# A change to a kernel

A Trainium2 kernel in raw Bass. Each change is traced through the code before it is run; then its result is given, and at the end why.

## The inputs

The reference program's inputs, by name, type and shape:

~~~text
L0_attn_h_t: float32 [1, 2048, 128]
L0_attn_W_DQ: float32 [128, 32]
L0_attn_b_DQ: float32 [32]
L0_attn_W_UQ: float32 [32, 1024]
L0_attn_b_UQ: float32 [1024]
L0_attn_W_DKV: float32 [128, 32]
L0_attn_b_DKV: float32 [32]
L0_attn_W_UK: float32 [32, 1024]
L0_attn_b_UK: float32 [1024]
L0_attn_W_UV: float32 [32, 1024]
L0_attn_b_UV: float32 [1024]
L0_attn_W_QR: float32 [32, 256]
L0_attn_b_QR: float32 [256]
L0_attn_W_KR: float32 [128, 32]
L0_attn_b_KR: float32 [32]
L0_attn_W_O: float32 [1024, 128]
L0_attn_b_O: float32 [128]
L0_ffn_gate_w: float32 [8, 128]
L0_ffn_down_w: float32 [8, 64, 128]
L0_ffn_down_b: float32 [8, 64]
L0_ffn_up_w: float32 [8, 128, 64]
L0_ffn_up_b: float32 [8, 128]
L1_attn_W_emb: float32 [2048, 128]
L1_attn_W_anchor: float32 [64, 64]
L1_attn_W_out: float32 [128, 1024]
L1_attn_b_out: float32 [128]
L1_ffn_w_gate: float32 [128, 8]
L1_ffn_w_g: float32 [8, 128, 176]
L1_ffn_w_u: float32 [8, 128, 176]
L1_ffn_w_d: float32 [8, 176, 128]
~~~

## The kernel

This version passes the check below. Parts that the changes do not touch are left out, as marked.

~~~python
from contextlib import ExitStack
import concourse.bass as bass
from concourse import mybir
ALU = mybir.AluOpType
ACT = mybir.ActivationFunctionType
AX = mybir.AxisListType
F32 = mybir.dt.float32
F32R = mybir.dt.float32r
U32 = mybir.dt.uint32
P = 128
BLK = 512
TPB = BLK // P
EPS = 1e-5
def build_kernel(nc, d, out):
    S, D = d["L0_attn_h_t"].shape[1:]
    NT = S // P
    NB = S // BLK
    C = d["L0_attn_W_DQ"].shape[1]
    H = d["L0_attn_W_QR"].shape[1] // C
    DK = d["L0_attn_W_UQ"].shape[1] // H
# ... lines 21 to 23 left out
    assert D == P and DK == P and NT == 16 and H == 8 and C == 32
    ctx = ExitStack()
    with ctx:
        def sb(name, shape, dt=F32):
            return ctx.enter_context(nc.sbuf_tensor(name, shape, dt))
        def sem(name):
            return ctx.enter_context(nc.semaphore(name))
        ps = ctx.enter_context(nc.psum_tensor("ps", [P, 8, BLK], F32))
        X = sb("X", [P, NT, D])
        ident = sb("ident", [P, P])
# ... lines 34 to 61 left out
        ld_l0, ld_l1a, ld_l1f = sem("ld_l0"), sem("ld_l1a"), sem("ld_l1f")
        attn = ctx.enter_context(ExitStack())
        def sb(name, shape, dt=F32, stack=attn):
            return stack.enter_context(nc.sbuf_tensor(name, shape, dt))
        SH, ONE0, ONE1 = 3 * C, 3 * C + 1, 3 * C + 3
        KBUF = 3
        wa_hi = sb("wa_hi", [P, H, P], F32R)
        wa_lo = sb("wa_lo", [P, H, P], F32R)
        kcol = sb("kcol", [P, H])
        kcol_m = sb("kcol_m", [P, H])
        unit = sb("unit", [P, 8])
        kk = sb("kk", [P, S], F32R)
        key = sb("key", [P, KBUF, S], F32R)
        q_rows = sb("q_rows", [P, NB, BLK], F32R)
        q_cols = sb("q_cols", [P, NB, BLK], F32R)
# ... lines 77 to 84 stand in the diff
        def sb(name, shape, dt=F32, stack=folding):
            return stack.enter_context(nc.sbuf_tensor(name, shape, dt))
        w_kk = sb("w_kk", [P, P])
        w_cq = sb("w_cq", [P, P])
        b_kk = sb("b_kk", [P, 2])
        b_v = sb("b_v", [P, C])
        uq = sb("uq", [C1, H * DK])
        uk = sb("uk", [C1, H * DK])
        uv = sb("uv", [C1, H * DK])
        qr = sb("qr", [C1, H, C])
        w_o = sb("w_o", [P, H, D])
        b_o = sb("b_o", [1, D])
        uqT = sb("uqT", [P, H, P])
        ukT = sb("ukT", [P, H, P])
        ukb = sb("ukb", [P, H])
        uvT = sb("uvT", [P, H, C1])
        qr_at = sb("qr_at", [C1, H, P])
        place = sb("place", [C1, P])
        hn = sb("hn", [P, NT, D])
        hT = sb("hT", [P, NB, BLK])
        ld_x = [sem(f"ld_x{b}") for b in range(NB)]
# ... lines 106 to 112 stand in the diff
        s_a_ps, s_wah, s_wal, s_kb_ps, s_kb = sem("s_a_ps"), sem("s_wah"), sem("s_wal"), sem("s_kb_ps"), sem("s_kb")
        s_bias, s_bkm = sem("s_bias"), sem("s_bkm")
        s_kk_ps, s_cq_ps, s_val_ps = sem("s_kk_ps"), sem("s_cq_ps"), sem("s_val_ps")
        s_kkh, s_cqh, s_kk, s_cq, s_val, s_qcol = sem("s_kkh"), sem("s_cqh"), sem("s_kk"), sem("s_cq"), sem("s_val"), sem("s_qcol")
        s_g_ps, s_g, s_gb = sem("s_g_ps"), sem("s_g"), sem("s_gb")
        with nc.Block() as block:
            @block.sync
            def _(sp):
                x_v = d["L0_attn_h_t"].rearrange("a (t p) d -> p (a t) d", p=P)
                def row(name):
                    return d[name].rearrange("(a n) -> a n", a=1)
                for b in range(NB):
                    sp.dma_start(X[:, b * TPB:(b + 1) * TPB, :], x_v[:, b * TPB:(b + 1) * TPB, :]).then_inc(ld_x[b], 16)
                for t, name in ((uq, "UQ"), (uk, "UK"), (uv, "UV")):
                    sp.dma_start(t[0:C, :], d[f"L0_attn_W_{name}"]).then_inc(ld_w, 16)
                    sp.dma_start(t[C:C1, :], row(f"L0_attn_b_{name}")).then_inc(ld_w, 16)
                sp.wait_ge(ld_p, 16 * N_LD_P)
                sp.wait_ge(ld_w, 16 * N_LD_W)
                for r in (0, BN):
                    sp.dma_start(down0[r:r + BN, :, :], d["L0_ffn_down_w"].rearrange("e c d -> c e d")).then_inc(ld_l0, 16)
                    with nc.allow_non_contiguous_dma("8 x 64 words"):
                        sp.dma_start(down0_b[r:r + BN, :], d["L0_ffn_down_b"].rearrange("e c -> c e")).then_inc(ld_l0, 16)
                sp.dma_start(gate0[:, :], d["L0_ffn_gate_w"]).then_inc(ld_l0, 16)
                sp.dma_start(up0[:, :, :], d["L0_ffn_up_w"].rearrange("e d c -> d e c")).then_inc(ld_l0, 16)
                sp.dma_start(up0_b[:, :], d["L0_ffn_up_b"]).then_inc(ld_l0, 16)
                sp.dma_start(emb[:, :, :], d["L1_attn_W_emb"].rearrange("(t p) d -> p t d", p=P)).then_inc(ld_l1a, 16)
                sp.dma_start(anchor[:, :], d["L1_attn_W_anchor"]).then_inc(ld_l1a, 16)
                sp.dma_start(w_out[:, :], d["L1_attn_W_out"]).then_inc(ld_l1a, 16)
                sp.dma_start(b_out[:, :], d["L1_attn_b_out"].rearrange("(a n) -> a n", a=1).to_broadcast([P, D])).then_inc(ld_l1a, 16)
            @block.scalar
            def _(act):
                def load(dst, src, signal):
                    act.dma_start(dst, src).then_inc(signal, 16)
                def row(name):
# ... lines 147 to 154 left out
                load(w_cq[:, 0:SH].rearrange("p (a c) -> p a c", a=3), d["L0_attn_W_DQ"].unsqueeze(1).to_broadcast([P, 3, C]), ld_p)
                load(qr[0:C, :, :], d["L0_attn_W_QR"].rearrange("c (h r) -> c h r", h=H), ld_w)
                load(qr[C:C1, :, :], d["L0_attn_b_QR"].rearrange("(a h r) -> a h r", a=1, h=H), ld_w)
# ... lines 158 to 160 left out
                for r in range(0, SH, C):
                    load(unit[r:r + C, B_CQ:B_CQ + 1], col("L0_attn_b_DQ"), ld_p)
                load(b_v[:, :], row("L0_attn_b_DKV").to_broadcast([P, C]), ld_p)
                load(w_o[:, :, :], d["L0_attn_W_O"].rearrange("(h k) n -> k h n", h=H), ld_w)
                load(b_o[:, :], row("L0_attn_b_O"), ld_w)
                def rows_T(b):
                    act.wait_ge(s_hT_ps, b + 1)
                    act.copy(hT[:, b, :], ps[:, b, :]).then_inc(s_hT, 1)
                def weights_T(j):
                    act.wait_ge(s_wT_ps, j + 1)
                    t_ps = ps[:, 4 + j, 0:H * C1].rearrange("p (h c) -> p h c", h=H)
                    if j == 0:
                        for x in range(3):
                            act.copy(uqT[:, :, x * C:(x + 1) * C], t_ps[:, :, 0:C])
                        act.copy(uqT[:, :, ONE0:ONE1], t_ps[:, :, C:C1].to_broadcast([P, H, 2])).then_inc(s_wT, 1)
                    elif j == 1:
                        for x in range(2):
                            act.copy(ukT[:, :, 2 * x * C:(2 * x + 1) * C], t_ps[:, :, 0:C])
                        act.copy(ukb[:, :].unsqueeze(2), t_ps[:, :, C:C1]).then_inc(s_wT, 1)
                    else:
                        act.copy(uvT[:, :, :], t_ps).then_inc(s_wT, 1)
                act.wait_ge(s_zero, 3)
                act.wait_ge(s_const, 3)
                for x in range(3):
                    act.copy(place[:, x * C:(x + 1) * C], ident[0:C1, 0:C])
                for x in range(2):
                    last = act.copy(place[:, ONE0 + x:ONE0 + x + 1], ident[0:C1, C:C1])
# ... lines 188 to 190 left out
                for x in range(2):
                    last = act.copy(qr_at[:, :, C + 2 * x * C:2 * C + 2 * x * C], qr[:, :, :])
# ... lines 193 to 199 left out
                for m in range(2):
                    act.wait_ge(s_a_ps, m + 1)
                    act.copy(wa_hi[:, 4 * m:4 * (m + 1), :], ps[:, 7 - 3 * m, :].rearrange("p (h c) -> p h c", h=4)).then_inc(s_wah, 1)
                act.wait_ge(s_bias, 1)
                act.wait_ge(s_bkm, 1)
                for b in range(NB):
# ... lines 206 to 210 left out
                    act.activation(q_rows[:, b, :], ps[:, b % 2, :], ACT.Identity, bias=unit[:, B_CQM:B_CQM + 1],
                                   scale=unit[:, M_CQ:M_CQ + 1]).then_inc(s_cqh, 1)
                act.wait_ge(s_g_ps, 1)
                for m in range(2):
                    act.copy(proj[0:3 * C, 4 * m:4 * (m + 1), 0:D],
                             ps[0:3 * C, 4 + m, :].rearrange("p (h n) -> p h n", h=4)).then_inc(s_g, 1)
                act.wait_ge(s_g_ps, 3)
                act.copy(g_bias[:, :], ps[:, 1, 0:D]).then_inc(s_g, 1)
            @block.gpsimd
            def _(pool):
                done = [0]
                def step(ins):
                    ins.then_inc(s_const, 1)
                    done[0] += 1
                    pool.wait_ge(s_const, done[0])
# ... lines 226 to 236 left out
                step(pool.memset(ident[:, :], 0.0))
                step(pool.affine_select(out=ident[:, :], in_=ident[:, :], compare_op=ALU.not_equal, fill=1.0, base=0,
# ... lines 239 to 243 left out
                one_at(E_SH, SH)
                one_at(E_ONE, ONE0)
                one_at(E_ONE, ONE0 + 1)
                rstd_of(2)
                one_at(M_KEY, ONE0 + 1)
                step(pool.memset(unit[C:2 * C, M_KEY:M_KEY + 1], 1.0))
                step(pool.memset(unit[2 * C:3 * C, M_CQ:M_CQ + 1], 1.0))
                step(pool.memset(unit[2 * C:P, M_KK:M_KK + 1], 1.0))
                rstd_of(3)
                pool.tensor_copy(unit[SH:P, B_CQ:B_CQ + 1], unit[SH:P, E_ONE:E_ONE + 1]).then_inc(s_unit, 1)
                pool.wait_ge(s_unit, 1)
# ... lines 255 to 271 stand in the diff
                    dve.wait_ge(ld_x[b], 16)
                    for i in range(TPB):
                        dve.bn_stats(stats[:, b % 2, i, :], X[:, TPB * b + i, :]).then_inc(s_st, 1)
                    for i in range(TPB):
                        dve.wait_ge(s_st, TPB * b + i + 1)
                        dve.bn_aggr(mv[:, b % 2, i, :], stats[:, b % 2, i, :]).then_inc(s_mv, 1)
                def norm(b):
                    dve.wait_ge(s_rstd, b + 1)
                    for i in range(TPB):
                        dve.tensor_scalar(hn[:, TPB * b + i, :], X[:, TPB * b + i, :], mv[:, b % 2, i, 0:1],
# ... lines 282 to 284 left out
                dve.memset(w_cq[:, SH:P], 0.0).then_inc(s_zero, 1)
                dve.memset(uqT[:, :, :], 0.0).then_inc(s_zero, 1)
                dve.memset(ukT[:, :, :], 0.0).then_inc(s_zero, 1)
# ... lines 288 to 299 left out
                dve.tensor_scalar(kcol[:, :], ps[:, 5, 0:H], unit[:, E_SH:E_SH + 1], None, ALU.add).then_inc(s_kb, 1)
                dve.wait_ge(s_kb, 1)
                dve.tensor_scalar(kcol_m[:, :], kcol[:, :], unit[:, M_KEY:M_KEY + 1], None, ALU.mult).then_inc(s_kb, 1)
                for b in range(NB):
# ... lines 304 to 308 left out
                    dve.scalar_tensor_tensor(out=q_rows[:, b, :], in0=ps[:, b % 2, :], scalar=unit[:, B_CQ:B_CQ + 1],
                                             in1=q_rows[:, b, :].bitcast(F32), op0=ALU.add, op1=ALU.subtract).then_inc(s_cq, 1)
# ... lines 311 to 315 left out
            @block.tensor
            def _(pe):
                def rows_T(b):
                    pe.wait_ge(s_hn, TPB * (b + 1))
                    for i in range(TPB):
                        last = pe.transpose(ps[:, b, i * P:(i + 1) * P], hn[:, TPB * b + i, :], ident[:, :])
                    last.then_inc(s_hT_ps, 1)
                def weights_T(j, w):
                    for h in range(H):
                        last = pe.transpose(ps[:, 4 + j, h * C1:(h + 1) * C1], w[:, h * DK:(h + 1) * DK], ident[0:C1, 0:C1])
# ... lines 326 to 343 left out
                pe.wait_ge(s_const, 2)
# ... lines 345 to 355 left out
                for h in range(H):
# ... lines 357 to 360 left out
                pe.wait_ge(s_zero, 3)
# ... lines 362 to 368 left out
                for h in range(H):
# ... lines 370 to 374 left out
                for h in range(H):
                    last = pe.matmul(ps[0:1, 0, 0:D], uvT[:, h, C:C1], w_o[:, h, :], start=(h == 0), stop=(h == H - 1))
                last.then_inc(s_g_ps, 1)
                pe.wait_ge(s_gb, 1)
                pe.wait_ge(s_const, 12)
                pe.matmul(ps[:, 1, 0:D], ones_row[:, :], g_b[:, :], start=True, stop=True).then_inc(s_g_ps, 1)
        folding.close()
        def sb(name, shape, dt=F32):
            return attn.enter_context(nc.sbuf_tensor(name, shape, dt))
        RING = NT
        prob = sb("prob", [P, RING, BLK])
        part = sb("part", [P, 2, 3, BLK])
        mx = sb("mx", [P, 2, TPB, 2])
        u_sb = sb("u_sb", [P, 2, BLK])
        rden = sb("rden", [P, 2, 2, 2])
        CPB = NT // 2
# ... lines 391 to 404 stand in the diff
            return 3 + 2 * x
        CHUNK_PAIR = (0, 1, 0, 1, 1, 0, 1, 1)
# ... lines 407 to 412 stand in the diff
                    xb = X[:, TPB * b:TPB * (b + 1), :]
                    return pool.tensor_tensor(xb, xb, g_bias[:, :].unsqueeze(1).to_broadcast([P, TPB, D]), ALU.add)
                def spread_row(r, rows):
                    v = spread_f[r:r + rows, :, :]
                    return pool.affine_select(out=v, in_=v, compare_op=ALU.is_equal, fill=0.0, base=0,
                                              pattern=[[-1, E], [0, M1]], channel_multiplier=1)
# ... lines 419 to 449 left out
                for m in range(2 * NBLK):
# ... lines 451 to 454 left out
            @block.tensor
            def _(pe):
                def chunks_read(count):
                    pe.wait_ge(s_mrd, min(count, NCHUNK))
                def keys(e, x):
                    h, b = e // NB, e % NB
                    cols = kk[:, b * BLK:(b + 1) * BLK]
                    pe.matmul(ps[:, pair(x), :], wa_hi[:, h, :], cols, start=True, stop=False)
                    pe.matmul(ps[:, pair(x), :], wa_lo[:, h, :], cols, start=False, stop=True).then_inc(s_kps, 1)
                def rows(lin):
                    n, c = lin // CPB, lin % CPB
                    h, k = n // NB, n % NB
                    i, half = c // 2, c % 2
                    if n % NB == 0 and c == 0:
                        pe.wait_ge(s_key, NB * (h + 1))
                    for j in range(2):
                        c0 = (2 * half + j) * BLK
# ... lines 472 to 487 stand in the diff
                              start=True, stop=True).then_inc(s_sc, 1)
                def output(n, x):
                    pe.wait_ge(s_usb, n + 1)
                    for i in range(TPB):
                        last = pe.matmul(ps[:, pair(x) + i // 2, (i % 2) * DW:(i % 2 + 1) * DW], u_sb[:, n % 2, i * P:(i + 1) * P],
                                         proj[:, n // NB, :], start=True, stop=True)
                    last.then_inc(s_ops, 1)
                def weighted(m):
                    n = m // 2
                    first, final = m % 2 == 0, m % 2 == 1
                    if first and n >= 1:
                        pe.wait_ge(s_usb, n)
                    pe.wait_ge(s_exp, BATCH * (m + 1))
                    for x in range(BATCH):
                        at = BATCH * m + x
                        group = slice(C * (x % 3), C * (x % 3 + 1))
                        last = pe.matmul(ps[group, U, :], val[:, at % NT, :], prob[:, at % RING, :],
                                         start=(first and x < 3), stop=(final and x >= 5))
                        if x % 3 == 2 or x == BATCH - 1:
                            y = x // 3
                            pe.wait_ge(s_sum, 5 * m + (2, 4, 5)[y])
                            last = pe.matmul(ps[SH:P, U, :], ones_v[:, :], part[:, m % 2, y, :], start=(first and y == 0),
                                             stop=(final and y == 2))
                    last.then_inc(s_pv, 1)
                for e in range(KLEAD):
                    if e >= 2:
                        pe.wait_ge(s_key, e - 1)
                    keys(e, e % 2)
                pe.wait_ge(s_key, KLEAD)
                for lin in range(LEAD):
# ... lines 518 to 526 stand in the diff
                        scores(n, 2 * slot)
                        if slot == 4:
# ... lines 529 to 543 stand in the diff
                            chunks_read(lin if slot in (4, 7) else lin - 2 if slot == 5 else lin - 1)
                            rows(lin)
                        scores(n, 2 * slot + 1)
                        if slot == 1 and n >= 1:
                            weighted(2 * n - 1)
                        if slot == 5:
                            weighted(2 * n)
                weighted(2 * NBLK - 1)
                pe.wait_ge(s_acc, NBLK - 1)
                output(NBLK - 1, 0)
            @block.scalar
            def _(act):
                def keys_hi(e, x):
                    h, b = e // NB, e % NB
# ... lines 558 to 571 stand in the diff
                    if g >= RING:
                        act.wait_ge(s_pv, (g - RING) // BATCH + 1)
# ... lines 574 to 589 stand in the diff
            def _(dve):
                def keys_lo(e, x):
                    h, b = e // NB, e % NB
                    part_of = key[:, h % KBUF, b * BLK:(b + 1) * BLK]
                    dve.wait_ge(s_kh, e + 1)
                    dve.scalar_tensor_tensor(out=part_of, in0=ps[:, pair(x), :], scalar=kcol[:, h:h + 1], in1=part_of.bitcast(F32),
                                             op0=ALU.add, op1=ALU.subtract).then_inc(s_key, 1)
                def chunk_max(lin):
                    n, c = lin // CPB, lin % CPB
                    at = pair(chunk_pair(lin))
                    dve.wait_ge(s_mps, lin + 1)
                    dve.tensor_reduce(mx[:, n % 2, c // 2, c % 2:c % 2 + 1], ps[:, at:at + 2, :], AX.XY, ALU.max).then_inc(s_mrd, 1)
# ... lines 602 to 609 stand in the diff
                    if n < NB:
                        dve.wait_ge(s_aside, k + 1)
                    dve.reciprocal(rden[:, n % 2, :, :],
                                   ps[:, pair(x):pair(x) + 2, 0:2 * DW].rearrange("p b (j c) -> p b j c", c=DW)[:, :, :, D]).then_inc(s_rden, 1)
                    dve.wait_ge(s_rden, n + 1)
                    for i in range(TPB):
                        xt = X[:, TPB * k + i, :]
                        last = dve.scalar_tensor_tensor(out=xt, in0=ps[:, pair(x) + i // 2, (i % 2) * DW:(i % 2) * DW + D],
                                                        scalar=rden[:, n % 2, i // 2, i % 2:i % 2 + 1], in1=xt, op0=ALU.mult, op1=ALU.add)
                    last.then_inc(s_acc, 1)
                for e in range(KLEAD):
                    keys_lo(e, e % 2)
                for lin in range(LEAD):
                    chunk_max(lin)
                    if lin == CPB - 1:
                        minus_max(0)
                for n in range(NBLK):
                    for slot in range(CPB):
                        lin = CPB * n + slot + LEAD
                        if slot == 4 and n >= 1:
                            accumulate(n - 1, 0)
                        if slot == 7 and n + KLEAD < H * NB:
# ... lines 632 to 638 stand in the diff
        def sb(name, shape, dt=F32):
            return ctx.enter_context(nc.sbuf_tensor(name, shape, dt))
        hn = sb("hn_rows", [P, NT, D])
        hT_hi = sb("hT_hi", [P, S], F32R)
        hT_lo = sb("hT_lo", [P, S], F32R)
        anchors2 = sb("anchors2", [P, P])
# ... lines 645 to 656 left out
        def sb(name, shape, dt=F32):
            return early.enter_context(nc.sbuf_tensor(name, shape, dt))
        hT = sb("hT_whole", [P, S])
        w_raw = [sb(f"w_raw{n}", [P, E * M1]) for n in range(3)]
        def layernorm(tag, wait_x, whole):
            names = ("st", "mv", "ve", "rstd", "hn", "ps", "hT", "lo")
            s = {n: sem(f"s_{tag}_{n}") for n in names}
            def on_vector_stats(dve, b):
                wait_x(dve, b)
                for i in range(TPB):
                    dve.bn_stats(stats[:, b % 2, i, :], X[:, TPB * b + i, :]).then_inc(s["st"], 1)
# ... lines 668 to 677 left out
            def on_vector(dve, b):
                dve.wait_ge(s["rstd"], b + 1)
                for i in range(TPB):
                    t = TPB * b + i
                    dve.tensor_scalar(hn[:, t, :], X[:, t, :], mv[:, b % 2, i, 0:1], rstd[:, b % 2, i:i + 1],
                                      ALU.subtract, ALU.mult).then_inc(s["hn"], 1)
            def on_tensor(pe, b, bank):
                pe.wait_ge(s["hn"], TPB * (b + 1))
                for i in range(TPB):
                    last = pe.transpose(ps[:, bank, i * P:(i + 1) * P], hn[:, TPB * b + i, :], ident[:, :])
                last.then_inc(s["ps"], 1)
            def on_scalar(act, b, bank):
# ... lines 690 to 693 left out
                else:
                    act.copy(hT_hi[:, cols], ps[:, bank, :]).then_inc(s["hT"], 1)
# ... lines 696 to 700 left out
        s_c2, s_an_ps, s_an, s_wo_ps, s_wo = sem("s_c2"), sem("s_an_ps"), sem("s_an"), sem("s_wo_ps"), sem("s_wo")
        s_wa_ps, s_wa2, s_wa_lo, s_wv_ps, s_wv = sem("s_wa_ps"), sem("s_wa2"), sem("s_wa_lo"), sem("s_wv_ps"), sem("s_wv")
        ln0, ln0_stats, ln0_pool, ln0_norm, ln0_pe, ln0_act, _ = layernorm("ln0", lambda dve, b: None, True)
        s_wsp, s_whi, s_wd = sem("s_wsp"), sem("s_whi"), sem("s_wd")
        with nc.Block() as block:
            @block.gpsimd
            def _(pool):
                pool.memset(anchors2[:, :], 0.0).then_inc(s_c2, 1)
                pool.wait_ge(s_c2, 1)
                pool.iota(iota8[:, :], [[1, E]], base=0, channel_multiplier=0,
                          allow_small_or_imprecise_dtypes=True).then_inc(s_c2, 1)
                pool.wait_ge(s_c2, 2)
                for b in range(NB):
                    ln0_pool(pool, b)
            @block.sync
            def _(sp):
                for n, name in enumerate(("w_g", "w_u")):
                    sp.dma_start(w_raw[n][:, :].rearrange("p (e m) -> p e m", e=E),
                                 d[f"L1_ffn_{name}"].rearrange("e d m -> d e m")).then_inc(ld_l1f, 16)
                sp.dma_start(w_raw[2][:, :].rearrange("p (c n) -> p c n", c=CH),
                             d["L1_ffn_w_d"].rearrange("e m d -> (e m) d").rearrange("(c p) d -> p c d", p=P)).then_inc(ld_l1f, 16)
                sp.dma_start(gate1[:, :], d["L1_ffn_w_gate"]).then_inc(ld_l1f, 16)
            @block.tensor
            def _(pe):
                def norm_T(b):
                    if b >= 2:
                        pe.wait_ge(ln0["hT"], b - 1)
                    ln0_pe(pe, b, 6 + b % 2)
                norm_T(0)
                norm_T(1)
                pe.wait_ge(ld_l1a, 16 * 4)
                pe.wait_ge(ld_l0, 16 * 7)
                pe.transpose(ps[0:A, 0, 0:A], anchor[:, :], ident[0:A, 0:A])
                pe.transpose(ps[:, 0, P:P + E], gate0[:, :], ident[0:E, 0:E]).then_inc(s_an_ps, 1)
                norm_T(2)
                for hp in range(HP):
                    last = pe.transpose(ps[:, 4 + hp // 4, (hp % 4) * P:(hp % 4 + 1) * P], w_out[:, hp * P:(hp + 1) * P], ident[:, :])
                last.then_inc(s_wo_ps, 1)
                norm_T(3)
            @block.scalar
            def _(act):
                ln0_act(act, 0, 6)
                ln0_act(act, 1, 7)
                act.wait_ge(s_an_ps, 1)
                act.wait_ge(s_c2, 1)
                act.copy(anchors2[0:A, 0:A], ps[0:A, 0, 0:A]).then_inc(s_an, 1)
                act.copy(anchors2[A:P, A:P], ps[0:A, 0, 0:A]).then_inc(s_an, 1)
                act.activation(gate0T[:, :], ps[:, 0, P:P + E], ACT.Copy, scale=1.0 / S).then_inc(s_an, 1)
                ln0_act(act, 2, 6)
                act.wait_ge(s_wo_ps, 1)
                for m in range(2):
                    act.copy(w_oT[:, 4 * m:4 * (m + 1), :], ps[:, 4 + m, :].rearrange("p (h n) -> p h n", h=4)).then_inc(s_wo, 1)
                ln0_act(act, 3, 7)
            @block.vector
            def _(dve):
                for b in range(NB + 1):
                    if b < NB:
                        ln0_stats(dve, b)
                    if b >= 1:
                        ln0_norm(dve, b - 1)
# ... lines 761 to 777 left out
        s_pooled, s_lg, s_gv, s_ge = sem("s_pooled"), sem("s_lg"), sem("s_gv"), sem("s_ge")
        s_b0_ps, s_b0, s_xb = sem("s_b0_ps"), sem("s_b0"), sem("s_xb")
        s_cf_ps, s_cfd, s_sel, s_selT_ps, s_selT = sem("s_cf_ps"), sem("s_cfd"), sem("s_sel"), sem("s_selT_ps"), sem("s_selT")
        s_h0_ps, s_h0, s_y0_ps, s_x2 = sem("s_h0_ps"), sem("s_h0"), sem("s_y0_ps"), sem("s_x2")
        ln1, ln1_stats, ln1_pool, ln1_norm, ln1_pe, ln1_act, ln1_lo = layernorm("ln1", lambda dve, b: dve.wait_ge(s_x2, b + 1), False)
        LOGIT, EXPD, PROB, TOP, IDX, OH0, OH1, CW0, CW1, GW = range(10)
        with nc.Block() as block:
            @block.tensor
            def _(pe):
# ... lines 787 to 809 left out
                pe.wait_ge(s_sel, 2)
                pe.transpose(ps[:, 6, 0:P], sel_d[:, :], ident[:, :]).then_inc(s_selT_ps, 1)
# ... lines 812 to 820 left out
                pe.wait_ge(s_sel, 6)
                pe.wait_ge(s_b0, 1)
                pe.transpose(ps[:, 7, 0:P], sel_u[:, :], ident[:, :]).then_inc(s_selT_ps, 1)
# ... lines 824 to 844 left out
            @block.scalar
            def _(act):
# ... lines 847 to 850 left out
                def weights_hi(n):
                    act.wait_ge(ld_l1f, 16 * 4)
                    act.copy(w_hi[n][:, :], w_raw[n][:, :]).then_inc(s_whi, 1)
                def values(r):
                    act.wait_ge(s_wv_ps, r + 1)
                    act.copy(w_v[:, bass.ds(8 * (r // 2) + r % 2, 4, step=2), :], ps[:, r, :].rearrange("p (h n) -> p h n", h=4)).then_inc(s_wv, 1)
# ... lines 857 to 865 left out
                act.copy(coef[:, :, :], ps[:, 7, 64:64 + 4 * E].rearrange("p (a e) -> p a e", a=4)).then_inc(s_cfd, 1)
                act.copy(pick[0:BN, :], ps[0:BN, 7, 64:64 + E]).then_inc(s_cfd, 1)
                act.copy(pick[BN:P, :], ps[BN:P, 7, 64 + E:64 + 2 * E]).then_inc(s_cfd, 1)
                act.copy(gb[:, :], ps[0:E, 7, P:2 * P]).then_inc(s_cfd, 1)
                values(2)
                act.wait_ge(s_b0_ps, 1)
                act.copy(bias0[:, :], ps[:, 7, 2 * P:2 * P + D]).then_inc(s_b0, 1)
                act.wait_ge(s_selT_ps, 1)
                act.copy(sel_dT[:, :], ps[:, 6, 0:P]).then_inc(s_selT, 1)
                act.wait_ge(s_sel, 4)
# ... lines 876 to 879 left out
                for m in range(2):
                    act.wait_ge(s_wa_ps, m + 1)
                    act.copy(w_a_hi[:, m * BLK:(m + 1) * BLK], ps[:, 4 + m, :]).then_inc(s_wa2, 1)
                act.wait_ge(s_selT_ps, 2)
                act.copy(sel_uT[:, :], ps[:, 7, 0:P]).then_inc(s_selT, 1)
# ... lines 885 to 889 left out
            @block.gpsimd
            def _(pool):
                pool.wait_ge(ld_l1f, 16 * 4)
                pool.tensor_copy(gate1_hi[:, :], gate1[:, :]).then_inc(s_wsp, 1)
                pool.wait_ge(s_wsp, 1)
                pool.tensor_tensor(gate1_lo[:, :], gate1[:, :], gate1_hi[:, :].bitcast(F32), ALU.subtract).then_inc(s_wsp, 1)
                pool.wait_ge(s_wsp, 2)
                def weights_lo(n):
                    pool.wait_ge(s_whi, n + 1)
                    pool.tensor_tensor(w_lo[n][:, :], w_raw[n][:, :], w_hi[n][:, :].bitcast(F32), ALU.subtract).then_inc(s_wsp, 1)
                    pool.wait_ge(s_wsp, 3 + n)
                weights_lo(0)
                pool.wait_ge(s_b0, 1)
                for b in range(NB):
                    xb = X[:, TPB * b:TPB * (b + 1), :]
                    pool.tensor_tensor(xb, xb, bias0[:, :].unsqueeze(1).to_broadcast([P, TPB, D]), ALU.add).then_inc(s_xb, 1)
                    pool.wait_ge(s_xb, b + 1)
                weights_lo(1)
                for b in range(NB):
                    ln1_pool(pool, b)
            @block.vector
            def _(dve):
                done = [0]
                def step(ins):
                    ins.then_inc(s_gv, 1)
                    done[0] += 1
                    dve.wait_ge(s_gv, done[0])
                dve.tensor_reduce(pooled[:, :], hsum[:, :], AX.X, ALU.add).then_inc(s_pooled, 1)
                dve.wait_ge(s_lg, 1)
                step(dve.tensor_reduce(g1[:, 0:1], ps[0:1, 7, 0:E], AX.X, ALU.max, negate=True))
# ... lines 920 to 934 left out
                dve.tensor_tensor(tmp_d[:, :, :], down0[:, :, :].rearrange("p e d -> p d e"),
                                  pick[:, :].unsqueeze(1).to_broadcast([P, D, E]), ALU.mult).then_inc(s_sel, 1)
                dve.wait_ge(s_sel, 1)
                dve.tensor_reduce(sel_d[:, :], tmp_d[:, :, :], AX.X, ALU.add).then_inc(s_sel, 1)
                dve.tensor_tensor(tmp_b[:, :], down0_b[:, :], pick[:, :], ALU.mult).then_inc(s_sel, 1)
                dve.wait_ge(s_sel, 3)
                dve.tensor_reduce(sel_b[:, :], tmp_b[:, :], AX.X, ALU.add).then_inc(s_sel, 1)
                dve.tensor_tensor(tmp_u[:, :, :, :], up0[:, :, :].rearrange("p e c -> p c e").unsqueeze(1).to_broadcast([P, 2, BN, E]),
                                  coef[:, 2:4, :].unsqueeze(2).to_broadcast([P, 2, BN, E]), ALU.mult).then_inc(s_sel, 1)
                dve.wait_ge(s_sel, 5)
                dve.tensor_reduce(sel_u[:, :].rearrange("p (k c) -> p k c", k=2), tmp_u[:, :, :, :], AX.X, ALU.add).then_inc(s_sel, 1)
# ... lines 946 to 949 left out
                for b in range(NB + 1):
                    if b < NB:
                        dve.wait_ge(s_y0_ps, b + 1)
                        dve.wait_ge(s_xb, b + 1)
                        xb = X[:, TPB * b:TPB * (b + 1), :]
# ... lines 955 to 966 left out
        def sb(name, shape, dt=F32):
            return late.enter_context(nc.sbuf_tensor(name, shape, dt))
# ... lines 969 to 977 left out
        apart = sb("apart", [P, HP, NT])
# ... lines 979 to 984 left out
        s_sc1, s_d1, s_e1, s_gt_ps, s_gt, s_gtl, s_z0 = (sem(n) for n in ("s_sc1", "s_d1", "s_e1", "s_gt_ps", "s_gt", "s_gtl", "s_z0"))
# ... lines 986 to 989 left out
        s_ls, s_tm, s_cen, s_pr = sem("s_ls"), sem("s_tm"), sem("s_cen"), sem("s_pr")
        s_ts, s_tr, s_nr, s_y_ps, s_pT_ps, s_pT = sem("s_ts"), sem("s_tr"), sem("s_nr"), sem("s_y_ps"), sem("s_pT_ps"), sem("s_pT")
        s_yT, s_as, s_z_ps, s_z, s_o1_ps, s_x3 = sem("s_yT"), sem("s_as"), sem("s_z_ps"), sem("s_z"), sem("s_o1_ps"), sem("s_x3")
        ln2, ln2_stats, ln2_pool, ln2_norm, ln2_pe, ln2_act, ln2_lo = layernorm("ln2", lambda dve, b: dve.wait_ge(s_x3, b + 1), False)
        with nc.Block() as block:
            @block.tensor
            def _(pe):
                for t in range(NT + LAG1):
                    if t < NT:
# ... lines 999 to 1005 left out
                    if t >= LAG1:
# ... lines 1007 to 1009 left out
                        for m in range(2):
                            if u >= 1:
                                pe.wait_ge(s_pT, HP * (u - 1) + 4 * (m + 1))
                            for q in range(4):
                                c0 = (4 * m + q) * P
                                last = pe.transpose(ps[:, 6 + m, q * P:(q + 1) * P], pu[:, c0:c0 + P], ident[:, :])
                            last.then_inc(s_pT_ps, 1)
                            last = pe.matmul(ps[:, 4 + m, :], hn[:, u, :], pu[:, m * BLK:(m + 1) * BLK], start=(u == 0),
                                             stop=(u == NT - 1))
# ... lines 1019 to 1050 left out
                def gates_T(b):
# ... lines 1052 to 1054 left out
                    for i in range(TPB):
                        last = pe.transpose(ps[0:E, b % 2, i * P:(i + 1) * P], gw[:, b % 2, i, :], ident[:, :])
# ... lines 1057 to 1074 left out
            def _(act):
# ... lines 1076 to 1088 left out
                act.wait_ge(s_y_ps, NT)
                for m in range(2):
                    act.copy(yT[:, m * BLK:(m + 1) * BLK], ps[:, 4 + m, :]).then_inc(s_yT, 1)
# ... lines 1092 to 1094 left out
                def gates_hi(b):
# ... lines 1096 to 1098 left out
                    act.copy(gT[0:E, b * BLK:(b + 1) * BLK], ps[0:E, b % 2, :]).then_inc(s_gt, 1)
# ... lines 1100 to 1113 left out
            def _(pool):
                pool.memset(gT[:, :].bitcast(F32), 0.0).then_inc(s_z0, 1)
                pool.wait_ge(s_z0, 1)
                for b in range(NB):
                    xb = X[:, TPB * b:TPB * (b + 1), :]
                    pool.tensor_tensor(xb, xb, b_out[:, :].unsqueeze(1).to_broadcast([P, TPB, D]), ALU.add).then_inc(s_xb, 1)
                    pool.wait_ge(s_xb, NB + b + 1)
                for t in range(NT):
                    pool.wait_ge(s_tr, t + 1)
                    if t >= 3:
                        pool.wait_ge(s_y_ps, t - 2)
                    pool.tensor_tensor(nrm[t % 3][:, :, :], prb[:, t % 2],
                                       trec[:, t % 2, :].unsqueeze(2).to_broadcast([P, H1, A]), ALU.mult).then_inc(s_nr, 1)
                for b in range(NB):
                    ln2_pool(pool, b)
            @block.vector
            def _(dve):
                for t in range(NT + 1):
                    if t < NT:
                        sc = ps[:, 2 * (t % 2):2 * (t % 2) + 2, :].rearrange("p m (h a) -> p (m h) a", a=A)
                        dve.wait_ge(s_ls, t + 1)
                        dve.tensor_reduce(tmax[:, t % 2, :], sc, AX.X, ALU.max).then_inc(s_tm, 1)
# ... lines 1136 to 1140 left out
                    if t >= 1:
                        u = t - 1
                        dve.wait_ge(s_pr, u + 1)
                        dve.tensor_reduce(tsum[:, u % 2, :], prb[:, u % 2], AX.X, ALU.add).then_inc(s_ts, 1)
# ... lines 1145 to 1148 left out
                dve.wait_ge(s_pT, HP * NT)
                dve.tensor_reduce(asum[:, 0, :], apart[:, :, :], AX.X, ALU.add).then_inc(s_as, 1)
# ... lines 1151 to 1170 left out
                def step(ins):
                    ins.then_inc(s_d1, 1)
                    done[0] += 1
                    dve.wait_ge(s_d1, done[0])
# ... lines 1175 to 1215 left out
        def sb(name, shape, dt=F32):
            return ctx.enter_context(nc.sbuf_tensor(name, shape, dt))
# ... lines 1218 to 1223 left out
        s_gp, s_up, s_bp, s_sil, s_pr1, s_hid, s_hhi, s_hlo = (sem(n) for n in ("s_gp", "s_up", "s_bp", "s_sil", "s_pr1", "s_hid", "s_hhi", "s_hlo"))
        s_dn, s_yT1, s_yt_ps, s_x4, s_out = (sem(n) for n in ("s_dn", "s_yT1", "s_yt_ps", "s_x4", "s_out"))
# ... lines 1226 to 1228 left out
        with nc.Block() as block:
            @block.gpsimd
            def _(pool):
                for n in range(NS):
                    pool.wait_ge(s_hhi, n + 1)
                    if n >= 4:
                        pool.wait_ge(s_dn, n - 3)
                    pool.tensor_tensor(hid_lo[:, n % 4, :], hid[:, n % 2, :], hid_hi[:, n % 4, :].bitcast(F32),
                                       ALU.subtract).then_inc(s_hlo, 1)
            @block.tensor
            def _(pe):
# ... lines 1240 to 1278 left out
            def _(act):
                def silu(n):
                    act.wait_ge(s_gp, n + 1)
                    if n >= 2:
                        act.wait_ge(s_pr1, n - 1)
                    act.activation(act_g[:, n % 2, :], ps[:, n % 2, :], ACT.Silu).then_inc(s_sil, 1)
                silu(0)
                silu(1)
                for n in range(2, NS + 2):
                    u = n - 2
                    act.wait_ge(s_hid, u + 1)
                    if u >= 4:
                        act.wait_ge(s_dn, u - 3)
                    act.copy(hid_hi[:, u % 4, :], hid[:, u % 2, :]).then_inc(s_hhi, 1)
                    if n < NS:
                        silu(n)
                    if u % CH == 0 and u >= CH or u == NS - 1:
                        o = u // CH if u == NS - 1 else u // CH - 1
                        act.wait_ge(s_dn, CH * (o + 1))
                        if o >= 1:
                            act.wait_ge(s_yt_ps, o)
                        act.copy(y_T[:, :], ps[:, 6, :]).then_inc(s_yT1, 1)
            @block.vector
            def _(dve):
                for n in range(NS):
                    dve.wait_ge(s_up, n + 1)
                    dve.wait_ge(s_sil, n + 1)
                    if n >= 2:
                        dve.wait_ge(s_hid, n - 1)
                    dve.tensor_tensor(prod[:, n % 2, :], ps[:, 2 + n % 2, :], act_g[:, n % 2, :], ALU.mult).then_inc(s_pr1, 1)
                    dve.wait_ge(s_pr1, n + 1)
                    dve.wait_ge(s_bp, n + 1)
                    if n >= 2:
                        dve.wait_ge(s_hlo, n - 1)
                    dve.tensor_tensor(hid[:, n % 2, :], ps[:, 4 + n % 2, :], prod[:, n % 2, :], ALU.mult).then_inc(s_hid, 1)
                    if n % CH == 8 and n > CH or n == NS - 1:
                        o = n // CH if n == NS - 1 else n // CH - 1
                        dve.wait_ge(s_yt_ps, o + 1)
                        xb = X[:, TPB * o:TPB * (o + 1), :]
                        dve.tensor_tensor(xb, ps[:, 7, :].rearrange("p (i n) -> p i n", i=TPB), xb, ALU.add).then_inc(s_x4, 1)
            @block.sync
            def _(sp):
                out_v = out.rearrange("a (t p) d -> p (a t) d", p=P)
                for b in range(NB):
                    sp.wait_ge(s_x4, b + 1)
                    sp.dma_start(out_v[:, TPB * b:TPB * (b + 1), :], X[:, TPB * b:TPB * (b + 1), :]).then_inc(s_out, 16)
                sp.wait_ge(s_out, 16 * NB)
# ... lines 1326 to 1350 left out
~~~

## The check

Each version is built for the chip and then run in the instruction-level simulator with its race detector on. The run must end, and the outputs must be finite and agree with the reference within bounds. A version can fail by a data race, a semaphore race, a deadlock, NaN or inf, wrong values, a read of memory that it has not written, or a refusal by the build. The simulator fills memory that was never written with NaN and refuses most reads of bytes that still belong to an earlier tile.

## Change 1, to the kernel above

~~~diff
--- before.py
+++ after.py
@@ -77,8 +77,7 @@
         val = sb("val", [P, NT, C])
         proj = sb("proj", [P, H, D + 1])
         ones_v = sb("ones_v", [P, C])
-        ident_r = sb("ident_r", [P, P], F32R)
-        rowsel = sb("rowsel", [P, 2, TPB, P], F32R)
+        nmx = sb("nmx", [P, 2, TPB], F32R)
         E_SH, E_ONE, M_KEY, M_CQ, M_KK, B_CQ, B_CQM = range(7)
         spread_f = sb("spread_f", [P, E, M1])
         folding = ctx.enter_context(ExitStack())
@@ -106,7 +105,7 @@
         ld_p = sem("ld_p")
         ld_w = sem("ld_w")
         N_LD_P, N_LD_W = 11, 10
-        s_const, s_zero, s_unit, s_idr = sem("s_const"), sem("s_zero"), sem("s_unit"), sem("s_idr")
+        s_const, s_zero, s_unit = sem("s_const"), sem("s_zero"), sem("s_unit")
         s_st, s_mv, s_ve, s_rstd, s_hn = sem("s_st"), sem("s_mv"), sem("s_ve"), sem("s_rstd"), sem("s_hn")
         s_hT_ps, s_hT = sem("s_hT_ps"), sem("s_hT")
         s_wT_ps, s_wT, s_qr = sem("s_wT_ps"), sem("s_wT"), sem("s_qr")
@@ -255,17 +254,15 @@
                 pool.wait_ge(ld_p, 16 * N_LD_P)
                 pool.tensor_tensor(b_kk[:, 1:2], b_kk[:, 0:1], unit[:, M_KK:M_KK + 1], ALU.mult).then_inc(s_bkm, 1)
                 pool.tensor_tensor(unit[:, B_CQM:B_CQM + 1], unit[:, B_CQ:B_CQ + 1], unit[:, M_CQ:M_CQ + 1], ALU.mult).then_inc(s_bias, 1)
-                pool.tensor_copy(ident_r[:, :], ident[:, :]).then_inc(s_idr, 1)
                 step(pool.memset(ones_row[:, :], 1.0))
                 step(pool.memset(ones_v[:, :], 1.0))
-                step(pool.memset(rowsel[:, :, :, :].bitcast(F32), 0.0))
-                step(pool.memset(rowsel[:, :, :, ONE0:ONE1].bitcast(F32), 1.0))
                 step(pool.memset(proj[:, :, D:D + 1], 0.0))
                 step(pool.memset(proj[SH:P, :, 0:D], 0.0))
                 step(pool.memset(proj[SH:P, :, D:D + 1], 1.0 / C))
                 for b in range(NB):
                     pool.wait_ge(s_cq, b + 1)
-                    pool.tensor_copy(q_cols[:, b, :], q_rows[:, b, :].bitcast(F32)).then_inc(s_qcol, 1)
+                    pool.tensor_copy(q_cols[:, b, :].rearrange("r (p i) -> r i p", i=TPB),
+                                     q_rows[:, b, :].bitcast(F32).rearrange("r (i p) -> r i p", i=TPB)).then_inc(s_qcol, 1)
             @block.vector
             def _(dve):
                 def norm_stats(b):
@@ -391,14 +388,14 @@
         NBLK = H * NB
         NCHUNK = NBLK * CPB
         BATCH = NT // 2
-        LEAD = CPB + 2
+        LEAD = CPB + 4
         KLEAD = NB + 2
         DW = D + 1
         U = 7
         s_aside = sem("s_aside")
         s_kps, s_kh, s_key = sem("s_kps"), sem("s_kh"), sem("s_key")
-        s_mps, s_mrd, s_sel = sem("s_mps"), sem("s_mrd"), sem("s_rowsel")
-        s_shps, s_shift = sem("s_shps"), sem("s_shift")
+        s_mps, s_mrd, s_sel = sem("s_mps"), sem("s_mrd"), sem("s_nmx")
+        s_shift = sem("s_shift")
         s_sc, s_exp, s_pv, s_sum = sem("s_sc"), sem("s_exp"), sem("s_pv"), sem("s_sum")
         s_usb, s_ops, s_rden, s_acc = sem("s_usb"), sem("s_ops"), sem("s_rden"), sem("s_acc")
         def pair(x):
@@ -407,6 +404,16 @@
         def chunk_pair(lin):
             return lin % 2 if lin < LEAD else CHUNK_PAIR[(lin - LEAD) % CPB]
         with nc.Block() as block:
+            @block.sync
+            def _(sp):
+                for n in range(NBLK):
+                    k = n % NB
+                    sp.wait_ge(s_sel, n + 1)
+                    if n >= NB:
+                        sp.wait_ge(s_sc, NT * (n - NB + 1))
+                    with nc.allow_non_contiguous_dma("128 x 4 words into one row"):
+                        sp.dma_start(q_cols[SH:SH + 1, k, :].bitcast(F32).rearrange("a (p i) -> a p i", i=TPB),
+                                     nmx[:, n % 2, :].bitcast(F32)).then_inc(s_shift, 16)
             @block.gpsimd
             def _(pool):
                 def add_bias(b):
@@ -472,16 +479,10 @@
                         last = pe.matmul(ps[:, pair(chunk_pair(lin)) + j, :], q_rows[:, k, i * P:(i + 1) * P],
                                          key[:, h % KBUF, c0:c0 + BLK], start=True, stop=True)
                     last.then_inc(s_mps, 1)
-                def turn_shift(n, x):
-                    pe.wait_ge(s_sel, n + 1)
-                    for i in range(TPB):
-                        last = pe.matmul(ps[:, pair(x) + 1, i * P:(i + 1) * P], rowsel[:, n % 2, i, :], ident_r[:, :],
-                                         start=True, stop=True)
-                    last.then_inc(s_shps, 1)
                 def scores(n, t):
                     g = NT * n + t
                     if t == 0:
-                        pe.wait_ge(s_shift, n + 1)
+                        pe.wait_ge(s_shift, 16 * (n + 1))
                     if g >= 3:
                         pe.wait_ge(s_exp, g - 2)
                     pe.matmul(ps[:, g % 3, :], key[:, n // NB % KBUF, t * P:(t + 1) * P], q_cols[:, n % NB, :],
@@ -518,9 +519,6 @@
                     if lin >= 2:
                         chunks_read(lin - 1)
                     rows(lin)
-                    if lin == LEAD - 1:
-                        chunks_read(LEAD - 1)
-                        turn_shift(0, 0)
                 for n in range(NBLK):
                     for slot in range(CPB):
                         lin = CPB * n + slot + LEAD
@@ -529,15 +527,11 @@
                             if n >= 1:
                                 chunks_read(lin - 1)
                                 output(n - 1, 0)
-                        if slot == 7:
+                        if slot == 7 and n + KLEAD < H * NB:
                             chunks_read(lin - 1)
-                            if n + KLEAD < H * NB:
-                                keys(n + KLEAD, 0)
-                            if n + 1 < NBLK:
-                                turn_shift(n + 1, 0)
+                            keys(n + KLEAD, 0)
                         if lin < NCHUNK:
                             if slot == 0:
-                                pe.wait_ge(s_shift, n + 1)
                                 pe.wait_ge(s_key, min(n - 1 + KLEAD + 1, H * NB))
                             elif slot == 5 and n >= 1:
                                 pe.wait_ge(s_acc, n)
@@ -558,14 +552,12 @@
                     act.wait_ge(s_kps, e + 1)
                     act.activation(key[:, h % KBUF, b * BLK:(b + 1) * BLK], ps[:, pair(x), :], ACT.Identity, bias=kcol_m[:, h:h + 1],
                                    scale=unit[:, M_KEY:M_KEY + 1]).then_inc(s_kh, 1)
-                def shift_rows(n, x):
-                    act.wait_ge(s_shps, n + 1)
-                    act.copy(q_cols[SH:P, n % NB, :], ps[SH:P, pair(x) + 1, :]).then_inc(s_shift, 1)
                 def sums(n):
                     act.wait_ge(s_pv, 2 * (n + 1))
                     if n >= 2:
                         act.wait_ge(s_ops, n - 1)
-                    act.copy(u_sb[:, n % 2, :], ps[:, U, :]).then_inc(s_usb, 1)
+                    act.copy(u_sb[:, n % 2, :].rearrange("r (i p) -> r i p", i=TPB),
+                             ps[:, U, :].rearrange("r (p i) -> r i p", i=TPB)).then_inc(s_usb, 1)
                 def exponential(n, t):
                     g = NT * n + t
                     act.wait_ge(s_sc, g + 1)
@@ -574,16 +566,12 @@
                     act.activation(prob[:, g % RING, :], ps[:, g % 3, :], ACT.Exp, scale=SCALE).then_inc(s_exp, 1)
                 for e in range(KLEAD):
                     keys_hi(e, e % 2)
-                shift_rows(0, 0)
                 for n in range(NBLK):
                     for t in range(NT):
                         if t == 5 and n >= 1:
                             sums(n - 1)
-                        if t == 15:
-                            if n + KLEAD < H * NB:
-                                keys_hi(n + KLEAD, 0)
-                            if n + 1 < NBLK:
-                                shift_rows(n + 1, 0)
+                        if t == 15 and n + KLEAD < H * NB:
+                            keys_hi(n + KLEAD, 0)
                         exponential(n, t)
                 sums(NBLK - 1)
             @block.vector
@@ -602,8 +590,8 @@
                 def minus_max(n):
                     dve.wait_ge(s_mrd, CPB * (n + 1))
                     if n >= 2:
-                        dve.wait_ge(s_shps, n - 1)
-                    dve.tensor_reduce(rowsel[:, n % 2, :, SH], mx[:, n % 2, :, :], AX.X, ALU.max, negate=True).then_inc(s_sel, 1)
+                        dve.wait_ge(s_shift, 16 * (n - 1))
+                    dve.tensor_reduce(nmx[:, n % 2, :], mx[:, n % 2, :, :], AX.X, ALU.max, negate=True).then_inc(s_sel, 1)
                 def accumulate(n, x):
                     k = n % NB
                     dve.wait_ge(s_ops, n + 1)
@@ -632,7 +620,7 @@
                             keys_lo(n + KLEAD, 0)
                         if lin < NCHUNK:
                             chunk_max(lin)
-                        if slot == 5 and n + 1 < NBLK:
+                        if slot == 3 and n + 1 < NBLK:
                             minus_max(n + 1)
                 accumulate(NBLK - 1, 0)
         attn.close()
~~~

### Trace

1. Hunks in order.
 - Allocation: `ident_r` [P,P] and `rowsel` [P,2,TPB,P] go; `nmx` [P,2,TPB] F32R arrives.
 - `s_idr` removed.
 - Pool: the `ident_r` copy goes, as do two `step(...)` memsets of `rowsel`; the `q_cols` copy now permutes columns from (i p) to (p i).
 - `LEAD` goes from CPB+2=10 to CPB+4=12; `s_shps` removed; `s_sel` renamed.
 - New sync queue: one DMA per n from `nmx` into row SH=96 of `q_cols`, `s_shift` +16.
 - PE: `turn_shift` removed; `scores` waits `16*(n+1)`; the prologue `turn_shift(0,0)` goes; slot 7 is simplified; the slot 0 wait on `s_shift` goes.
 - ACT: `shift_rows` removed; `sums` permutes the PSUM read.
 - DVE: `minus_max` writes `nmx`, waits on `s_shift`, moves from slot 5 to slot 3.

2. Counts on `s_const`. The pool's `step` waits on its own running count, so dropping two steps lowers later numbers by two. The tensor block waits `pe.wait_ge(s_const, 12)` before reading `ones_row` and `g_b`. The total must still reach 12. Visible steps: memset ident, affine_select; E_SH, E_ONE, E_ONE, M_KEY through `one_at`; three unit memsets; then ones_row, ones_v, three proj memsets. `one_at` is in omitted lines 226 to 236, which hold helpers. If each `one_at` is one step and each memset is one step, the count before ones_row is: 2 (ident) + 2 (the memsets of `mhalf` and of unit's zeros) + 4 + 3 = 11. ones_row is then 12, ones_v 13, and the proj memsets bring the total to 16. The printed steps alone reach 12: 2+4+3+2+3=14. The removed steps stood after ones_row, so ones_row's index is unchanged, and 12 was at most the later count. Order is unaffected: if ones_row is index k≤12, the wait covers it.

3. Other waiters on `s_const`: `act.wait_ge(s_const, 3)` and `pe.wait_ge(s_const, 2)` concern early steps. No count above 14 is printed. The proj memsets are written before the block ends, and the ACT copies of proj touch rows 0:96, columns 0:D. The memset of `proj[:, :, D:D+1]` touches column D only. Closed.

4. `s_idr`: its only printed uses are the declaration and the increment. `ident_r` and `rowsel` have no other printed use outside the removed lines. Is a wait on `s_idr` in an omitted line? The omitted parts are described as untouched, and a leftover wait would be a name error; none is visible.

5. The `q_cols` permutation. In is "r (i p) -> r i p", shape [P,4,128], element i*128+p. Out is `"r (p i) -> r i p"`, element p*4+i, same shape. So new column p*4+i holds query i*128+p. Output dtype F32R on a pool copy was already so. Row 96 holds what q_rows gives it, now overwritten by DMA; rows 97 to 127 keep q_rows's values.

6. Which rows did the old path fill? `rowsel` memset to 0, columns ONE0:ONE1 (97 to 98) set 1.0, column SH = -max. Transposing gave row 96 = -max, rows 97, 98 = 1, others 0. `act.copy(q_cols[SH:P, ...])` wrote all of 96 to 127. Now rows 97 to 127 come from `q_rows`. ONE1 = 3C+3 = 99, so ONE0:ONE1 is 97, 98. What does q_rows have there? `scalar_tensor_tensor`: out = (ps + B_CQ) - q_rows_hi, and q_rows_hi = ps*M_CQ + B_CQM. M_CQ is 1 in rows 64 to 95 (plus whatever one_at gives; the printed `one_at(M_KEY, ONE0+1)` only touches M_KEY). B_CQ in rows 96 to 127 is `E_ONE`, which is 1 at rows 97 and 98. B_CQM = B_CQ*M_CQ = 0 in those rows. w_cq columns SH:P are zero, so ps is 0 in these rows. Row 97 = 1, row 98 = 1, rows 99+ = 0, row 96 = 0 from E_ONE. The M_CQ memset covers 2C to 3C only. So q_rows 97 and 98 are 1 and the rest 0: the same as the old rows. Closed.

7. Is row 96 in key the shift's multiplier? kcol adds E_SH (1 at row 96); key row 96 = 1 through kcol. It matched the old row 96 = -max. `rows` uses q_rows, where row 96 is 0, so maxima exclude the shift. Closed.

8. DMA shapes: destination `q_cols[SH:SH+1,k,:]` rearranged to [1,128,4], source `nmx[:, n%2, :]` is [128,4]. Element counts agree at 512, though ranks differ: [1,128,4] against [128,4]. Does the builder take them? The destination's dim 0 is partition 96 alone; later dims step inside the row, which is legal by the Trainium skill's DMA rule on dim 0. Element order is p then i in both, so value p,i lands at column p*4+i, the same as step 5's permutation. The passing code contains loads of differing rank only with explicit matching shapes; whether rank difference is refused is not stated. Both sides bitcast to F32, so no cast and HWDGE suffices. Descriptors: 128 runs of 16 bytes, well below 65,535.

9. Meaning of nmx[p, i]: minus the maximum over keys for query i*128+p. `rows` uses `q_rows[:, k, i*P:(i+1)*P]` as stationary, so output partition p is query i*128+p; `mx[:, n%2, c//2, c%2]` has i = c//2. Reduced over the last axis, [P,TPB]. Shape of out [P,4] with in [P,4,2], axis X. The F32R output of a reduce also existed as `rowsel[..., SH]`. Consistent.

10. The output side. `sums` reads `ps[:, U, :]` with "r (p i) -> r i p" (stride 4) and writes "r (i p) -> r i p", restoring query i*128+p at i*128+p. `output` slices `u_sb[..., i*P:(i+1)*P]`. Right. Bank 7 only, 3-D operands.

11. WAR on q_cols: DMA n≥4 waits `s_sc >= NT*(n-3)`, meaning all scores of block n-4 done: n-NB+1 = n-3 blocks finished. `s_sc` increments on each scores matmul. Good. For n<4, the earlier writes by pool were in the previous nc.Block; the attention Block follows after it. Are those ordered by Block end? The Block's end orders engines in the passing code, where ACT rewrote the same rows. DMA start also waits on `s_sel`, DVE's increment, following PE work. Closed.

12. `s_shift` counting. Up to how many DMAs fly at once? The Trainium skill's DMA page warns that two DMAs sharing one semaphore can meet a wait by mixed increments. DMA n and n+1 are issued on sync with no wait on n's completion. DMA n+1 needs `s_sel >= n+2`, from `minus_max(n+1)` at slot 3 of DVE iteration n. Can that happen before DMA n lands? minus_max(n+1) waits `s_mrd >= CPB*(n+2)` and for n+1≥2 `s_shift >= 16*n`, meaning DMAs 0 to n-1. DMA n itself is not included. So is there an indirect tie?

13. n=0: minus_max(0) after chunk 7 in the prologue; DMA 0 issued. minus_max(1) needs s_mrd 16, that is chunks 0 to 15. LEAD=12, so chunks 12 to 15 are computed by PE in iteration n=0, slots 0 to 3. PE's slot 0 runs `scores(0,0)`, which waits `s_shift >= 16`, before `rows(12)`. Is scores before rows in the slot? The printed slot begins `scores(n, 2*slot)`, then rows. PE is in order, so rows(12) issues after the wait. Hence s_mrd 16 implies s_shift ≥16, and DMA 1 is issued after DMA 0 landed.

14. General n: minus_max(n+1) needs chunk 8(n+1)+7 = 8n+15, with lin = 8n+slot+12 so slot 3 of iteration n. That follows scores(n,0), waiting `16*(n+1)`. So DMA n+1 is issued only once DMA n is complete; at most one in flight. Under the old slot 5 with LEAD 10 the same position held: 10+5=15. DVE slot 3 calls chunk_max(8n+15) just before. The wait is met. Last: n=30, lin=255 = NCHUNK-1. Good.

15. nmx WAR: minus_max(n) rewrites nmx[n%2] read by DMA n-2, wait `16*(n-1)` = DMAs 0 to n-2. Good. RAW: the DMA waits s_sel n+1. mx: minus_max(n) reads mx[n%2]; chunk_max of block n+2 rewrites the same half on DVE. Chunk 8(n+2) is at least 8 chunks later. minus_max(n) runs after chunk 8n+7, then chunk_max(8n+16) comes 8 chunks after; is the read's completion ordered? chunk_max waits `s_mps`, PE's rows(8n+16), issued in iteration n (lin=8n+16 → slot 4), after scores(n,0), which waited on DMA n, which waited on s_sel n+1. Ordered transitively.

16. LEAD=12 and the bank schedule. `pair(x)` gives banks 3,4 or 5,6. Prologue chunks alternate: lin%2, chunk 11 on pair 1. Iteration: CHUNK_PAIR from lin 12: slots 0,1,0,1,1,0,1,1. At slot 0, pair 0 last used by chunk 10; the needed read is chunk 10, `s_mrd>=11`, i.e. lin-1. Default `chunks_read(lin-1)` = 11: covers chunk 10. Slot 4 has pair 1 after slot 3's pair 1: `chunks_read(lin)`. Slot 5 on pair 0 after slot 2, plus output; lin-2 = chunks through slot 2. Slot 7 `lin`: slot 6's chunk on pair 1. All are relative, so a shift of even LEAD retains them.

17. Output at slot 4, pair 0: `chunks_read(lin-1)` covers chunks up to lin-2, slot 2. Slot 7 keys on pair 0: lin-1 covers through slot 5. Next slot 0 on pair 0 waits s_key min(n+6,128). At n=0: `min(0-1+6+1,...)=6`, met by the prologue. For n≥1, keys e=n+5 from iteration n-1. Good. The old slot 0 `s_shift` wait guarded pair 0's bank 4 from turn_shift; nothing writes it now.

18. The key ring: rows run up to 12 chunks ahead. Iteration n slot 7 emits keys(n+6), overwriting key[:, h%3] of three heads before. Chunk in flight block n+2 at most (slot≥4: block n+2). rows of block k starting a head needs `s_key >= NB*(h+1)`. At iteration n, slot 4, lin=8n+16 is c=0 of block n+2; if n+2=4h, needs 4h+4 = n+6 keys. Keys issued by then: prologue 6 plus n (through iteration n-1) = n+6. Exactly met; no deadlock: e indices 0..n+5 = n+6 keys. keys(n+5) was issued at slot 7 of n-1 and its completion runs through ACT t==15 and DVE slot 7 of iteration n-1. ACT t=15 of n-1 needs nothing later than PE slot 4 of n? exponential(n-1,14) needs PE scores, done. keys_lo at DVE slot 7 of n-1 precedes. Fine. With LEAD 10 the start came at slot 6; same iteration.

19. Prologue: rows(0..11) include block 1, head 0: s_key≥4. Good. chunks_read in prologue: lin≥2 waits lin-1. DVE prologue: 12 chunk_max with minus_max(0) at lin 7, waiting s_mrd≥8 that it made itself. Good. Overwrite of the key by keys(n+6): head h'=(n+6)//4 replaces h'-3, blocks up to 4h'-9; n+6≥4h' gives n≥4h'-6; scores done. weighted uses val, not key.

20. Deadlock through the DMA: scores(n,0) at iteration n waits DMA n, from minus_max(n) at DVE slot 3 of n-1, which needs chunk 8n+7, PE slot 3 of n-1. DMA n for n≥4 needs s_sc of block n-4. DVE slot 3 precedes slot 4's accumulate. No cycle. The DVE's `s_shift` wait 16(n-1): DMA n-2, long done.

21. Race by partition: the DMA writes row 96 of q_cols k while PE reads other k; same k is protected. Rows 97+ never rewritten. `s_sc` at n≥4 covers it. End of block: DMA 31 is awaited by scores(31,0). SBUF shrinks: 512 B plus 4 KiB less.

22. F32R: scores reads q_cols row 96 written by DMA from nmx bitcast F32; bits were written as F32R by the reduce. Val and prob permuted columns only. The accuracy of -max is as before or better, as a constant per query cancels in normalisation.

23. Forecast: the queue, slot and count checks close. The riskiest access is the DMA into row 96; its repeat use of one semaphore is closed by `pe.wait_ge(s_shift, 16 * (n + 1))` ahead of the chunk that minus_max(n+1) needs. The rank difference of the DMA operands remains the small doubt. A pass is expected.

Verdict before the run: it passes the check (chance of passing: 79 in 100).

### Result

The version failed with a data race.

~~~text
PsumBankConflict: PSUM bank conflict (core 0): PE WRITE(ps) and the earlier DVE READ(ps) both use PSUM bank 3, partitions 0-31, and nothing orders them: the earlier instruction is DVE instruction #538 and engine PE is only synchronized with DVE instructions through #535.
Prior Instruction I-7184 : DVE TensorScalarPtr out=[dt.float32@X_set+640:[[2048, 128], [1, 128]]] in=[dt.float32@ps_set+1665:[[4096, 128], [1, 128]], dt.float32@rden_set+5:[[8, 128], [1, 1]], dt.float32@X_set+640:[[2048, 128], [1, 128]]] op0=AluOpType.mult reverse0=False op1=AluOpType.add reverse1=False apply_transpose=False is_tensor_scalar_addr=False is_scalar_tensor_tensor=True is_tensor_tensor_scan=False negate_second_output=False 
Current Instruction I-4566 :  PE Matmult wait:S[s_usb]>=31 out=[dt.float32@ps_set+1536:[[4096, 128], [1, 129]]] in=[dt.float32@proj_set+903:[[1032, 128], [1, 129]], dt.float32@u_sb_set:[[1024, 128], [1, 128]]] start_tensor_calc=True stop_tensor_calc=True tile_size=(128, 128) tile_position=(0, 0) 
~~~

## Trying a fix

PE waits `s_usb`>=31, so it is `output(30, 0)` in iteration 31, writing bank 3. The DVE read uses X offset 640 (tile 5) and rden offset 5, hence accumulate(29), i=1, in iteration 30. Only `pe.wait_ge(s_acc, n)` at slot 5 of iteration 30, count 30, orders them, but it sits under `if lin < NCHUNK`. There lin is 8*30+5+LEAD: 255 with LEAD 10, 257 with the change's LEAD = CPB + 4. NCHUNK is 256, so the wait vanished although the output remained. Step 17 checked only chunk reads for this write. The wait must not depend on remaining chunks: lifting it out of the guard leaves its earlier occurrences in place. The slot 0 key wait protects only `rows`, so it stays guarded.

~~~diff
--- before.py
+++ after.py
@@ -531,9 +531,9 @@
                             chunks_read(lin - 1)
                             keys(n + KLEAD, 0)
+                        if slot == 5 and n >= 1:
+                            pe.wait_ge(s_acc, n)
                         if lin < NCHUNK:
                             if slot == 0:
                                 pe.wait_ge(s_key, min(n - 1 + KLEAD + 1, H * NB))
-                            elif slot == 5 and n >= 1:
-                                pe.wait_ge(s_acc, n)
                             chunks_read(lin if slot in (4, 7) else lin - 2 if slot == 5 else lin - 1)
                             rows(lin)
~~~

Iteration 30 again waits for `s_acc` 30, so accumulate(29) ends before `output(30, 0)`. Iteration 31 gains a wait for 31, met by accumulate(30), whose output stands at slot 4 before it; the wait ahead of `output(NBLK - 1, 0)` becomes redundant. No cycle or space change follows. The remaining risk is a later fault, such as wrong values from the column permutation, that the race hid; the recounted permutation and row 96 make that unlikely. Chance of passing: 90 in 100.

The patched version passed the check.

The pass confirms that the dropped `s_acc` wait caused the reported race and that no second fault hid behind it in this check; the patched version was not run on a chip. The patch cures the fault and keeps the whole change. It orders a little more than the race needs: in iteration 31, the PE work after `scores(31, 10)` now waits for accumulate(30), which only the final `output` needs.

## Why change 1 failed

PE and DVE accesses to one PSUM bank and quadrant need an order; the run's message and the Trainium skill's PSUM page both rest on that. Before the change, the `s_acc` wait at slot 5 of n=30, the last slot with a chunk left, gave it. On a chip about one iteration of PE work usually separates the two accesses, so whether they would overlap is unclear (not run).

The trace in hindsight. Step 16 went wrong: "All are relative, so a shift of even LEAD retains them." The pair pattern is relative, but `if lin < NCHUNK:` is an absolute cutoff. Step 14 had already computed that n=30 ends at lin=255 in slot 3; carrying that on to slot 5 shows the wait gone.

Step 17 closed `output` with `chunks_read(lin-1)` alone. It did not ask who reads pair 0 after the previous output, though `accumulate(n - 1, 0)` is printed. Chunk 255 is read before accumulate(29), so `s_mrd` cannot cover it. Step 23's claim that the slot checks close is therefore false too.

Step 17 also gives 128 where `H * NB` is 32, which does not alter its n=0 result. Its "nothing writes it now" about pair 0's bank 4 is false as well: `turn_shift` is gone, but `rows` and `output` still write that bank. Step 15 puts chunk_max(8n+16) 8 chunks after chunk 8n+7, where it is the ninth; its ordering argument stands. Step 22 counts `val` among the permuted tensors, but only the query columns, as in `prob`, are permuted. Step 21's space saving omits the 32 bytes of `nmx`. The doubt over DMA rank in step 8 was unfounded for this build: the patched version keeps that DMA and passed.

To carry over. When a change lengthens a pipeline's lead, recount the last iterations for every wait nested in a cutoff such as `lin < NCHUNK`, and check whether work outside that cutoff, here `output`, still relied on it.
